# Mamba block, then top-6 mixture of experts with a shared expert

A Trainium2 kernel in raw Bass, and a series of changes to it. Each change is traced through the code, then its result is given.

The kernel runs three phases over 16 blocks of 256 rows: a Mamba block with routing, 64 routed experts, and a shared expert with the weighted sum of the routed rows. Each engine has its own program, and `pipeline` staggers the stages of an item over successive turns: the first and last turns are unrolled and the middle ones run in a loop two turns at a time. Engines are ordered by semaphores alone: `need` waits for a count of a given item, and `start` gives each such semaphore a credit of two items. Pool gathers the rows of each expert and scatters the results with indirect DMAs in four main tiles. An expert with more than 512 rows takes a further branch, `tail`, of two more tiles with its own semaphores.

## The inputs

The reference program's inputs, by name, type and shape:

~~~text
L0_attn_x: float32 [16, 256, 256]
L0_attn_in_proj_w: float32 [1288, 256]
L0_attn_conv_w: float32 [768, 4]
L0_attn_conv_b: float32 [768]
L0_attn_dt_bias: float32 [8]
L0_attn_A_log: float32 [8]
L0_attn_D: float32 [8]
L0_attn_norm_w: float32 [512]
L0_attn_out_proj_w: float32 [256, 512]
L0_ffn_gate_w: float32 [64, 256]
L0_ffn_w_gate: float32 [64, 176, 256]
L0_ffn_w_up: float32 [64, 176, 256]
L0_ffn_w_down: float32 [64, 256, 176]
L0_ffn_sh_gate: float32 [352, 256]
L0_ffn_sh_up: float32 [352, 256]
L0_ffn_sh_down: float32 [256, 352]
~~~

## The kernel

This version passes the check below. Parts that the changes do not touch are left out, as marked.

~~~python
from contextlib import ExitStack
import numpy as np
import concourse.bass as bass
from concourse import mybir
FP32 = mybir.dt.float32
BF16 = mybir.dt.bfloat16
I32 = mybir.dt.int32
U32 = mybir.dt.uint32
ALU = mybir.AluOpType
ACT = mybir.ActivationFunctionType
AX = mybir.AxisListType
P = 128
NB, SEQ, DM = 16, 256, 256
NT = NB * SEQ
TPB = SEQ // P
KD = DM // P
DI, DS, NH, HD, KW = 512, 128, 8, 64, 4
CD = DI + 2 * DS
CT = CD // P
XT = DI // P
CB, CC = XT, XT + 1
DIN = 2 * DI + 2 * DS + NH
NE, TOPK, FE, FS = 64, 6, 176, 352
CAP = 2 * ((NT * TOPK + NE - 1) // NE)
CAPT = CAP // P
MAIN = 4
MR = MAIN * P
EXTRA = CAPT - MAIN
F1 = FE - P
UO = 64
GW = 2 * P + UO + F1
FT = (FS + P - 1) // P
F2 = FS - (FT - 1) * P
NSLOT = NE * CAP
NQ = NE * CAPT // P
SKIP = 1 << 20
EPS = 1e-5
PER = dict(
# ... lines 39 to 51 left out
ROUND = {name: k for per in PER.values() for name, k in per.items()}
CREDIT = 2
def build(nc, T):
    ctx = ExitStack()
    with ctx:
        def sb(name, shape, dt=FP32, stack=ctx):
            return stack.enter_context(nc.sbuf_tensor(name, shape, dt))
        def sem(name):
            return ctx.enter_context(nc.semaphore(name))
        def pair(name):
            return [sem(name + "0"), sem(name + "1")]
        S = {name: sem(name) for name in ROUND}
# ... lines 64 to 88 left out
        def sa(name, shape, dt=FP32):
            return sb(name, shape, dt, pa)
# ... lines 91 to 120 left out
        BT = sa("BT", [P, P])
        M = sa("M", [P, TPB, NH, P])
# ... lines 123 to 143 left out
        def sbb(name, shape, dt=FP32):
            return sb(name, shape, dt, pb)
# ... lines 146 to 151 left out
        hid = [sbb(f"hid{i}", [P, 2, MR]) for i in range(2)]
        eo = [sbb(f"eo{i}", [P, MAIN, DM]) for i in range(2)]
        t_xg, t_out = sbb("t_xg", [P, DM]), sbb("t_out", [P, DM])
        t_xgT, t_sg, t_hd = (sbb(n, [P, 2, P]) for n in "t_xgT t_sg t_hd".split())
# ... lines 156 to 163 left out
        bank = [ctx.enter_context(nc.psum_tensor(f"bank{i}", [P, 512], FP32)) for i in range(8)]
        h_dram = nc.dram_tensor("h_rows", [NT, DM], FP32, kind="Internal").ap()
        table = nc.dram_tensor("slot_table", [NSLOT, 2], FP32, kind="Internal").ap()
        y_rows = nc.dram_tensor("y_rows", [NT * TOPK, DM], FP32, kind="Internal").ap()
        def start(eng, which):
            for name, k in PER[which].items():
                eng.sem_inc(S[name], CREDIT * k)
        def hold(eng):
            if eng is nc.gpsimd:
                eng.sem_inc(tick_pool, 1)
            elif eng is nc.sync:
                eng.sem_inc(tick_sp, 1)
        def hold_dve(i):
            if not isinstance(i, int):
                nc.vector.sem_inc(tick_dve, 1)
        def wait(eng, s, value):
            if isinstance(value, int) and value == 0:
                return
            eng.wait_ge(s, value)
            if not isinstance(value, int):
                hold(eng)
        def need(eng, name, i, n=None):
            if isinstance(i, int) and i < 0:
                return
            k = ROUND[name]
            wait(eng, S[name], i * k + ((k if n is None else n) + CREDIT * k))
        def pipeline(eng, items, lags, work, peel=0):
            lo = max(lags) + max(lags) % 2 + peel
            hi = items + min(lags)
            hi -= (hi - lo) % 2
            def at(m, par, n=None):
                out = []
                for lag in lags:
                    q = par - lag
                    on = n is None or 0 <= n - lag < items
                    out.append((m * 2 + q, m + q // 2, q % 2) if on else None)
                return out
            for n in range(min(lags), lo):
                work(*at(n // 2, n % 2, n))
            with eng.Fori(lo // 2, hi // 2) as m:
                for par in range(2):
                    work(*at(m, par))
            for n in range(hi, items + max(lags)):
                work(*at(n // 2, n % 2, n))
        def phase_a_over(eng):
            eng.wait_ge(cnt_sb, 3)
            for q in range(2):
                eng.wait_ge(sc_table[q], NB // 2 * TPB * TOPK * 16)
                eng.wait_ge(st_h[q], (NB // 2 + 1) * 16)
        block = ctx.enter_context(nc.Block())
        @block.sync
        def _(sp):
            for q in range(2):
                sp.sem_inc(st_h[q], 16)
            sp.dma_start(x_all[:, 0:TPB * DM].rearrange("p (t d) -> p t d", d=DM),
                         T["x"][0:SEQ].rearrange("(t p) d -> p t d", p=P)).then_inc(ld_x0, 16)
            sp.dma_start(hpar[:], T["hpar"][None, :, :].to_broadcast([P, 3, NH])).then_inc(ld_small, 16)
            sp.dma_start(convp[:], T["convp"]).then_inc(ld_small, 16)
            sp.dma_start(normw[:], T["normw"]).then_inc(ld_small, 16)
            sp.dma_start(wo[:], T["wo"]).then_inc(ld_small, 16)
            sp.dma_start(wg[:], T["wg"]).then_inc(ld_small, 16)
            sp.dma_start(win[:], T["win"]).then_inc(ld_w, 16)
            sp.dma_start(x_all[:, TPB * DM:].rearrange("p (t d) -> p t d", d=DM),
                         T["x"][SEQ:].rearrange("(t p) d -> p t d", p=P)).then_inc(ld_x1, 16)
            sp.dma_start(wsu[:], T["wsu"]).then_inc(ld_c, 16)
            sp.dma_start(wsd[:], T["wsd"]).then_inc(ld_c, 16)
            sp.wait_ge(const_pool, 2)
            sp.dma_start(table.rearrange("(p s) c -> p s c", p=P), table0[:]).then_inc(st_table, 16)
            def load_expert(e, m, par):
                need(sp, "e_D_ps", e - 2)
                need(sp, "e_tail", e - 2)
                sp.dma_start(we[par][:], T["we"][bass.ts(e, P), :]).then_inc(ld_we[par], 16)
                sp.dma_start(we1[par][0:F1, :], T["we1"][bass.ts(e, F1), :]).then_inc(ld_we[par], 16)
            load_expert(0, 0, 0)
            load_expert(1, 0, 1)
            def store_h(b):
                if b:
                    need(sp, "b_hn", b[0])
                    sp.dma_start(h_dram[bass.ts(b[0], SEQ), :].rearrange("(t p) d -> p t d", p=P), h[:]
                                 ).then_inc(st_h[b[2]], 16)
            pipeline(sp, NB, [1], store_h)
            phase_a_over(sp)
            sp.dma_start(tab[:], table.rearrange("(q g s) c -> g q s c", g=P, s=P)).then_inc(ld_table, 16)
            most = sp.value_load(cnt_i[0:1, NE:NE + 1])
            with sp.If(most > CAP):
                sp.dma_start(y_rows.rearrange("(p r) d -> p r d", p=P),
                             zero_row[:, None, :].to_broadcast([P, NT * TOPK // P, DM])).then_inc(y_zero, 16)
                sp.wait_ge(y_zero, 16)
                sp.sem_inc(tick_sp, 1)
# ... lines 253 to 256 left out
            def load_y(b, m, par):
                need(sp, "s_acc", b - 2, 12)
                sp.dma_start(yb[par][:], y_rows[bass.ts(b, SEQ * TOPK), :].rearrange(
                    "(t p k) d -> p t k d", p=P, k=TOPK)).then_inc(ld_y[par], 16)
            def store_out(b, m, par):
                need(sp, "s_out", b)
                sp.dma_start(T["out"][bass.ts(b, SEQ), :].rearrange("(t p) d -> p t d", p=P), fin[par][:]
                             ).then_inc(st_out[par], 16)
            for q in range(2):
                sp.wait_ge(sc_y[q], NE // 2 * MAIN * 16)
            sp.wait_ge(y_ready, 1)
            sp.wait_ge(const_pool, 6)
            load_y(0, 0, 0)
            load_y(1, 0, 1)
            with sp.Fori(1, NB // 2) as m:
                for par in range(2):
                    store_out(m * 2 + par - 2, m - 1, par)
                    load_y(m * 2 + par, m, par)
            for b in range(NB - 2, NB):
                store_out(b, b // 2, b % 2)
            for q in range(2):
                sp.wait_ge(st_out[q], (NB // 2 + 1) * 16)
        @block.gpsimd
        def _(pool):
# ... lines 281 to 310 left out
            def scatter_slots(c, t):
                for k in range(t * TOPK, (t + 1) * TOPK):
                    pool.indirect_dma_start(
                        table, bass.IndirectOffsetOnAxis(ap=slot_i[c[2]][:, k:k + 1], axis=0),
                        pay[c[2]][:, k, :], None, bounds_check=NSLOT - 1, oob_is_err=False
                    ).then_inc(sc_table[c[2]], 16)
            def rows(a, b, c):
                if a:
# ... lines 319 to 349 left out
                if c:
                    scatter_slots(c, 1)
            pipeline(pool, NB, [0, 1, 2], rows)
            phase_a_over(pool)
            for i in range(2):
# ... lines 355 to 360 left out
            def gather(e, m, par):
                need(pool, "e_T_ps", e - 2)
                wait(pool, ga_x[par], m * (MAIN * 16))
                pool.tensor_copy(g_idx[par][:], tok_idx[:, bass.ds(e * CAPT, MAIN)]).then_inc(S["e_gidx"], 1)
                need(pool, "e_gidx", e)
                for j in range(MAIN):
                    pool.indirect_dma_start(
                        xg[par][:, j, :], None, h_dram,
                        bass.IndirectOffsetOnAxis(ap=g_idx[par][:, j:j + 1], axis=0),
                        bounds_check=NT - 1, oob_is_err=False).then_inc(ga_x[par], 16)
            def scatter(e, m, par):
                wait(pool, sc_y[par], m * (MAIN * 16))
                pool.tensor_copy(s_idx[par][:], row_idx[:, bass.ds(e * CAPT, MAIN)]).then_inc(S["e_sidx"], 1)
                need(pool, "e_sidx", e)
                need(pool, "e_eoa", e)
                need(pool, "e_eov", e)
                for j in range(MAIN):
                    pool.indirect_dma_start(
                        y_rows, bass.IndirectOffsetOnAxis(ap=s_idx[par][:, j:j + 1], axis=0),
                        eo[par][:, j, :], None, bounds_check=NT * TOPK - 1, oob_is_err=False
                    ).then_inc(sc_y[par], 16)
            def tail(e):
                n = pool.value_load(cnt_i[0:1, bass.ds(e, 1)])
                with pool.If(n > MR):
                    r = pool.snap(tails)
                    for j in range(EXTRA):
                        i = r * EXTRA + j
                        if j:
                            wait(pool, t_sc, i * 16)
                        pool.tensor_copy(t_i[:, 0:1], tok_idx[:, bass.ds(e * CAPT + (MAIN + j), 1)])
                        pool.tensor_copy(t_i[:, 1:2], row_idx[:, bass.ds(e * CAPT + (MAIN + j), 1)]).then_inc(t_idx, 1)
                        wait(pool, t_idx, i + 1)
                        pool.indirect_dma_start(t_xg[:], None, h_dram,
                                                bass.IndirectOffsetOnAxis(ap=t_i[:, 0:1], axis=0),
                                                bounds_check=NT - 1, oob_is_err=False).then_inc(t_ga, 16)
                        wait(pool, t_eo, i + 1)
                        pool.indirect_dma_start(y_rows, bass.IndirectOffsetOnAxis(ap=t_i[:, 1:2], axis=0),
                                                t_out[:], None, bounds_check=NT * TOPK - 1, oob_is_err=False
                                                ).then_inc(t_sc, 16)
                    wait(pool, t_sc, (r * EXTRA + EXTRA) * 16)
                    pool.reg_add(tails, tails, 1)
                pool.sem_inc(tick_pool, 1)
            def expert_rows(g, d):
                if g:
                    gather(*g)
                if d:
                    scatter(*d)
                    tail(d[0])
            pipeline(pool, NE, [0, 3], expert_rows, peel=2)
            pool.sem_inc(const_pool, 1)
            def finish(b):
                if b:
                    need(pool, "s_acc", b[0], 18)
                    pool.tensor_tensor(c_rs[:], c_ve[:], neghalf[:], ALU.pow).then_inc(S["s_rs"], 1)
                    wait(pool, st_out[b[2]], (b[1] + 1) * 16)
                    for t in range(TPB):
                        need(pool, "s_acc", b[0], 19 + t)
                        pool.tensor_tensor(fin[b[2]][:, t], cn[:, t], x_all[:, bass.ts(b[0] * TPB + t, DM)],
                                           ALU.add).then_inc(S["s_out"], 1)
            pipeline(pool, NB, [1], finish)
        @block.tensor
        def _(pe):
            start(pe, "tensor")
            def mm(out, lhsT, rhs, first=True, last=True):
                return nc.tensor.matmul(out, lhsT, rhs, start=first, stop=last)
            def rotate(out, in_):
                return nc.tensor.transpose(out, in_, ident[:])
# ... lines 428 to 431 left out
            def mamba(a, b, c):
                if b:
                    B = xbc[b[2]]
# ... lines 435 to 456 left out
                if a:
                    need(pe, "a_norm", a[0])
                    need(pe, "b_st", a[0] - 2)
                    for k in range(KD):
                        for t in range(TPB):
                            last = rotate(bank[0][:, k * SEQ + t * P:k * SEQ + (t + 1) * P],
                                          xn[:, t, bass.ts(k, P)])
                    last.then_inc(S["a_xT_ps"], 1)
                if c:
                    need(pe, "b_hn", c[0])
                    if a:
                        need(pe, "a_xT", a[0])
                    else:
                        need(pe, "b_st", c[0])
                    for k in range(KD):
                        for t in range(TPB):
                            last = rotate(bank[0][:, k * SEQ + t * P:k * SEQ + (t + 1) * P],
                                          h[:, t, bass.ts(k, P)])
                    last.then_inc(S["c_hT_ps"], 1)
                if a:
                    need(pe, "a_xT", a[0])
                    need(pe, "b_dif", a[0] - 1)
                    for k in range(CT):
# ... lines 480 to 560 left out
            def gate_up(par, out, xT_, cols):
                for k, (at, n) in enumerate(((0, P), (P, P), (2 * P, UO + F1))):
                    for d in range(KD):
                        last = mm(out(k)[0:n], we[par][:, d * GW + at:d * GW + at + n], xT_[:, d, cols],
                                  d == 0, d == KD - 1)
                    yield last
            def down(par, out, hd, cols):
                mm(out, hd[:, 0, cols], we[par][:, KD * GW:], True, False)
                return mm(out, hd[:, 1, cols], we1[par][:], False, True)
            def expert(t, g, d):
                if t:
                    wait(pe, ga_x[t[2]], (t[1] + 1) * (MAIN * 16))
                    need(pe, "e_xTa", t[0] - 1)
                    need(pe, "e_xTv", t[0] - 1)
# ... lines 575 to 578 left out
                if g:
                    wait(pe, ld_we[g[2]], (g[1] + 1) * 32)
                    need(pe, "e_xTa", g[0])
                    need(pe, "e_xTv", g[0])
# ... lines 583 to 586 left out
                if d:
# ... lines 588 to 590 left out
                    for j in range(MAIN):
                        last = down(d[2], bank[5 + j // 2][:, bass.ts(j % 2, DM)], hid[d[2]], bass.ts(j, P))
                        if j % 2:
                            last.then_inc(S["e_D_ps"], 1)
                    n = pe.value_load(cnt_i[0:1, bass.ds(d[0], 1)])
                    with pe.If(n > MR):
                        r = pe.snap(tails)
                        for j in range(EXTRA):
# ... lines 599 to 608 left out
                            down(d[2], bank[7][:, 0:DM], t_hd, slice(0, P)).then_inc(t_D_ps, 1)
                        pe.wait_ge(t_eo, r * EXTRA + EXTRA)
                        pe.reg_add(tails, tails, 1)
                    pe.sem_inc(S["e_tail"], 1)
# ... lines 613 to 617 left out
            def shared(u, d):
                if u:
                    o = 3 * u[2]
                    need(pe, "s_hid", u[0] - 2)
                    cols = bass.ts(u[0], SEQ)
                    for k, parts in enumerate((((0, P), (P, P)), ((FS, P), (FS + P, P)),
                                               ((2 * P, F2), (FS + 2 * P, F2)))):
                        for i, (at, n) in enumerate(parts):
                            for dd in range(KD):
                                last = mm(bank[o + k][0:n, bass.ts(i, SEQ)], wsu[:, dd, at:at + n],
                                          hT_all[:, dd, cols], dd == 0, dd == KD - 1)
                        last.then_inc(S["s_U_ps"], 1)
                if d:
                    need(pe, "s_hid", d[0])
                    need(pe, "s_acc", d[0] - 2, 3)
                    for t in range(TPB):
                        for f in range(FT):
                            n = P if f < FT - 1 else F2
                            last = mm(bank[6 + d[2]][:, bass.ts(t, DM)], s_hd[0:n, f, bass.ts(t, P)],
                                      wsd[0:n, f, :], f == 0, f == FT - 1)
                    last.then_inc(S["s_D_ps"], 1)
            pipeline(pe, NB, [0, 1], shared)
        @block.scalar
        def _(act):
# ... lines 642 to 645 left out
            f(expA[:], hpar[:, 1, :], ACT.Exp).then_inc(const_act, 1)
            def mamba(a, b, c):
                if b:
                    act.preload_act_table_set("natural_log_exp_and_others")
# ... lines 650 to 672 left out
                if a:
                    need(act, "a_act", a[0] - 1)
                    for k in range(CT):
                        if k % 2 == 0:
                            need(act, "a_xbc_ps", a[0], k + 2)
                        f(acc[:, k, :], bank[2 + k // 2][:, bass.ts(k % 2, SEQ)], ACT.Identity,
                          bias=convp[:, k, KW:KW + 1], scale=convp[:, k, KW - 1:KW]).then_inc(S["a_conv0"], 1)
                    need(act, "b_yg", a[0] - 2)
                    for t in range(TPB):
# ... lines 682 to 686 left out
                if b:
                    need(act, "b_st_ps", b[0])
                    need(act, "b_yo_ps", b[0] - 1)
                    f(state[:], bank[0][:], ACT.Copy).then_inc(S["b_st"], 1)
                    need(act, "b_ms", b[0] - 1)
                    for t in range(TPB):
# ... lines 693 to 699 left out
                    for t in range(TPB):
                        need(act, "b_yT_ps", b[0], t + 1)
                        f(yT[:, t], bank[7 if t == 0 else 1][:], ACT.Copy).then_inc(S["b_yT"], 1)
                act.preload_act_table_set("natural_log_exp_and_others")
                if a:
# ... lines 705 to 711 left out
                if c:
                    need(act, "c_top", c[0], 7)
                    need(act, "c_slot", c[0] - 1)
                    for t in range(TPB):
                        f(e64[:, t], lg[:, t], ACT.Exp, bias=nmx[:, t:t + 1], accum_out=esum[:, t:t + 1]
                          ).then_inc(S["c_exp"], 1)
                        f(e6[:, t], mx[:, t, 0:TOPK], ACT.Exp, bias=nmx[:, t:t + 1]).then_inc(S["c_exp"], 1)
            pipeline(act, NB, [0, 1, 2], mamba)
            phase_a_over(act)
            tails = act.alloc_register("act_tails")
            act.reg_mov(tails, 0)
            def expert(t, g, d):
                if t:
                    need(act, "e_T_ps", t[0], 1)
# ... lines 726 to 733 left out
                if d:
                    need(act, "e_D_ps", d[0], 1)
                    wait(act, sc_y[d[2]], d[1] * (MAIN * 16))
                    f(eo[d[2]][:, 0:2, :].rearrange("p j d -> p (j d)"), bank[5][:], ACT.Copy
                      ).then_inc(S["e_eoa"], 1)
                    n = act.value_load(cnt_i[0:1, bass.ds(d[0], 1)])
                    with act.If(n > MR):
                        r = act.snap(tails)
                        for j in range(EXTRA):
                            i = r * EXTRA + j
                            act.wait_ge(t_T_ps, i + 1)
                            f(t_xgT[:].rearrange("p k s -> p (k s)"), bank[7][:, 0:KD * P], ACT.Copy).then_inc(t_xT, 1)
                            act.wait_ge(t_G_ps, i + 1)
                            f(t_sg[:, 0, :], bank[7][:, 0:P], ACT.Silu).then_inc(t_silu, 1)
                            f(t_sg[0:F1, 1, :], bank[7][0:F1, 2 * P:3 * P], ACT.Silu).then_inc(t_silu, 1)
                            act.wait_ge(t_D_ps, i + 1)
                            f(t_out[:], bank[7][:, 0:DM], ACT.Copy).then_inc(t_eo, 1)
                        act.reg_add(tails, tails, 1)
                    act.nop()
            pipeline(act, NE, [1, 2, 3], expert, peel=2)
            def shared(u):
                if u:
                    o = 3 * u[2]
                    need(act, "s_hid", u[0] - 1)
                    need(act, "s_U_ps", u[0], 1)
                    f(s_sg[:, 0:2, :].rearrange("p k s -> p (k s)"), bank[o][:], ACT.Silu).then_inc(S["s_silu"], 1)
                    need(act, "s_U_ps", u[0])
                    f(s_sg[0:F2, 2, :], bank[o + 2][0:F2, 0:SEQ], ACT.Silu).then_inc(S["s_silu"], 1)
            pipeline(act, NB, [0], shared)
        @block.vector
        def _(dve):
# ... lines 765 to 768 left out
            dve.wait_ge(const_act, 1)
            v.tensor_scalar(negA[:], expA[:], -1.0, None, ALU.mult).then_inc(const_dve, 1)
            v.tensor_copy(Dx[:], hpar[:, 2, :][:, :, None].to_broadcast([P, NH, HD])).then_inc(const_dve, 1)
            for k in range(XT):
                v.tensor_scalar(wo[:, k, :], wo[:, k, :], normw[:, k:k + 1], None, ALU.mult).then_inc(const_dve, 1)
            v.memset(cnt[:], 0.0).then_inc(const_dve, 1)
            v.memset(cnt16[:], 0.0).then_inc(const_dve, 1)
            dve.wait_ge(const_dve, 4 + XT)
            dve.wait_ge(ld_x0, 16)
            def moments(name, n, src, st, mv, ve):
                item, base = name
                hold_dve(base)
                for t in range(TPB):
                    v.bn_stats(out=st[:, t, :], in_=src(t)).then_inc(S[item], 1)
                need(dve, item, base, n + 2)
                hold_dve(base)
                for t in range(TPB):
                    v.bn_aggr(out=mv[:, t, :], in_=st[:, t, :]).then_inc(S[item], 1)
                need(dve, item, base, n + 4)
                v.tensor_scalar(ve[:], mv[:, :, 1], EPS, None, ALU.add).then_inc(S[item], 1)
            def bc(ap, n):
                shape = list(ap.shape) + [n]
                return ap[(slice(None),) * len(ap.shape) + (None,)].to_broadcast(shape)
            def heads(ap):
                return ap.rearrange("p (h d) -> p h d", h=NH)
            def mamba(a, b, c):
# ... lines 795 to 800 left out
                if b:
# ... lines 802 to 805 left out
                    v.tensor_tensor(Gm[:], bank[1][:, 0:TPB * P].rearrange("p (t l) -> p t l", t=TPB),
                                    tri[:, None, :].to_broadcast([P, TPB, P]), ALU.mult).then_inc(S["b_small"], 1)
                    v.tensor_copy(cum[:].rearrange("p t h -> p (t h)"), bank[1][:, 256:272]).then_inc(S["b_small"], 1)
                    v.tensor_copy(BT[:], bank[1][:, 384:512]).then_inc(S["b_small"], 1)
# ... lines 810 to 829 left out
                                        ).then_inc(S["b_xdt"], 1)
                    need(dve, "b_exp", b[0], 3)
                    need(dve, "b_xdt", b[0], 1)
                    v.tensor_tensor(heads(xw[:]), heads(xdt[:, 0]), bc(wleft[:], HD), ALU.mult
                                    ).then_inc(S["b_xdt"], 1)
                if a:
                    for s in range(1, KW):
                        for k in range(CT):
                            if s == 1:
                                if k % 2 == 0:
                                    need(dve, "a_conv0", a[0], k + 2)
                            else:
                                need(dve, "a_conv", a[0], (s - 2) * CT + k + 1)
                            v.scalar_tensor_tensor(
                                out=acc[:, k, s:], in0=bank[2 + k // 2][:, k % 2 * SEQ:(k % 2 + 1) * SEQ - s],
                                scalar=convp[:, k, KW - 1 - s:KW - s], in1=acc[:, k, s:],
                                op0=ALU.mult, op1=ALU.add).then_inc(S["a_conv"], 1)
                    need(dve, "a_dt_ps", a[0])
                    need(dve, "a_dt", a[0] - 1)
                    v.tensor_tensor(dtx[:], bank[0][:, 0:TPB * NH].rearrange("p (t h) -> p t h", t=TPB),
# ... lines 850 to 862 left out
                    need(dve, "b_y", b[0], 3)
                    v.tensor_tensor(yg[:, 1], bank[1][:], yoff[:], ALU.add).then_inc(S["b_y"], 1)
                if c:
                    need(dve, "c_lg_ps", c[0])
                    need(dve, "c_exp", c[0] - 1)
                    need(dve, "c_slot", c[0] - 1)
                    need(dve, "c_pos_ps", c[0] - 1)
                    v.tensor_copy(lg[:].rearrange("p t e -> p (t e)"), bank[6][:, 0:TPB * NE]).then_inc(S["c_top"], 1)
                    need(dve, "c_top", c[0], 1)
                    hold_dve(c[0])
                    for t in range(TPB):
                        v.max(mx[:, t, :], lg[:, t, :]).then_inc(S["c_top"], 1)
                    need(dve, "c_top", c[0], 3)
                    hold_dve(c[0])
                    for t in range(TPB):
                        v.max_index(ix[:, t, :], mx[:, t, :], lg[:, t, :]).then_inc(S["c_top"], 1)
                    v.tensor_scalar(nmx[:], mx[:, :, 0], -1.0, None, ALU.mult).then_inc(S["c_top"], 1)
                    need(dve, "c_top", c[0], 5)
                    v.tensor_copy(ixf[:], ix[:, :, 0:TOPK]).then_inc(S["c_top"], 1)
                    need(dve, "c_top", c[0], 7)
                    v.tensor_tensor(oh[:], iota_e[:, None, None, :].to_broadcast([P, TPB, TOPK, NE]),
                                    bc(ixf[:], NE), ALU.is_equal).then_inc(S["c_top"], 1)
                    need(dve, "c_top", c[0], 8)
# ... lines 886 to 888 left out
                if a:
                    need(dve, "a_sp", a[0])
                    need(dve, "b_xdt", a[0] - 2)
                    need(dve, "b_cum_ps", a[0] - 2)
                    v.scalar_tensor_tensor(out=dt[a[2]][:], in0=dtx[:], scalar=0.0, in1=dtl[:], op0=ALU.max,
                                           op1=ALU.add).then_inc(S["a_dt"], 1)
                    need(dve, "a_dt", a[0], 1)
                    v.tensor_tensor(dA[a[2]][:], dt[a[2]][:], negA[:, None, :].to_broadcast([P, TPB, NH]),
                                    ALU.mult).then_inc(S["a_dt"], 1)
                if b:
# ... lines 899 to 901 left out
                if c:
                    def nth(n):
                        need(dve, "c_slot", c[0], n)
                    def done(ins):
                        ins.then_inc(S["c_slot"], 1)
                    need(dve, "c_pos_ps", c[0])
                    done(v.tensor_tensor(sel[:], oh[:], bank[6][:, 2 * NE:4 * NE].rearrange(
                        "p (t e) -> p t e", t=TPB)[:, :, None, :].to_broadcast([P, TPB, TOPK, NE]), ALU.mult))
                    done(v.tensor_tensor(cnt[:], cnt[:], chosen[:, 0, :], ALU.add))
                    nth(1)
# ... lines 912 to 922 left out
                    done(v.tensor_tensor(p6[:], e6[:], bc(rsum[:], TOPK), ALU.mult))
                    done(v.tensor_scalar(fits[:], pk[:], float(CAP), None, ALU.is_lt))
                    nth(9)
                    done(v.tensor_reduce(out=s6[:], in_=p6[:], axis=AX.X, op=ALU.add))
                    wait(dve, sc_table[c[2]], c[1] * (TPB * TOPK * 16))
                    done(v.tensor_tensor(slot_i[c[2]][:].rearrange("p (t k) -> p t k", t=TPB), slot[:], over[:],
                                         ALU.add))
                    nth(11)
                    done(v.tensor_scalar(s6e[:], s6[:], 1e-20, None, ALU.add))
                    done(v.tensor_tensor(pay[c[2]][:], pay[1 - c[2]][:], step_pay[:], ALU.add))
                    nth(13)
# ... lines 934 to 939 left out
                if b:
                    need(dve, "b_rms", b[0])
                    need(dve, "b_out_ps", b[0])
                    for t in range(TPB):
                        v.tensor_scalar(ao[:, t], bank[5][:, bass.ts(t, DM)], rms[:, t:t + 1], None, ALU.mult
                                        ).then_inc(S["b_ao"], 1)
                    need(dve, "b_ao", b[0], 2)
# ... lines 947 to 950 left out
                                        ALU.subtract, ALU.mult).then_inc(S["b_aon"], 1)
                    need(dve, "b_x1", b[0])
                    moments(("b_h", b[0]), 0, lambda t: x_all[:, bass.ts(b[0] * TPB + t, DM)], h_st, h_mv, h_ve)
                    need(dve, "b_hrs", b[0])
                    need(dve, "c_hT_ps", b[0] - 1)
                    wait(dve, st_h[1 - b[2]], (b[1] + (1 if b[2] == 0 else 2)) * 16)
                    for t in range(TPB):
                        v.tensor_scalar(h[:, t], x_all[:, bass.ts(b[0] * TPB + t, DM)], h_mv[:, t, 0:1],
                                        h_rst[:, t:t + 1], ALU.subtract, ALU.mult).then_inc(S["b_hn"], 1)
            pipeline(dve, NB, [0, 1, 2], mamba, peel=2)
            dve.wait_ge(cnt_ps, 1)
            v.tensor_copy(cnt_i[:, 0:NE], bank[0][:, 0:NE]).then_inc(cnt_sb, 1)
            v.tensor_reduce(out=cnt[:, 0:1], in_=bank[0][:, 0:NE], axis=AX.X, op=ALU.max).then_inc(cnt_sb, 1)
            dve.wait_ge(cnt_sb, 2)
            v.tensor_copy(cnt_i[:, NE:NE + 1], cnt[:, 0:1]).then_inc(cnt_sb, 1)
            phase_a_over(dve)
            dve.wait_ge(tab_ps, 2 * NQ)
            for q in range(NQ):
                v.tensor_copy(tok_idx[:, bass.ts(q, P)], bank[0][:, bass.ts(q, P)]).then_inc(tab_sb, 1)
# ... lines 970 to 972 left out
            dve.reg_mov(tails, 0)
            def expert(t, g, d):
                if t:
                    need(dve, "e_T_ps", t[0])
                    need(dve, "e_G_ps", t[0] - 2)
                    v.tensor_copy(xgT[t[2]][:, 1, :], bank[1][:]).then_inc(S["e_xTv"], 1)
                if g:
                    need(dve, "e_D_ps", g[0] - 2)
                    need(dve, "e_G_ps", g[0])
                    need(dve, "e_silu", g[0], 1)
# ... lines 983 to 987 left out
                if d:
                    need(dve, "e_D_ps", d[0])
                    wait(dve, sc_y[d[2]], d[1] * (MAIN * 16))
                    v.tensor_copy(eo[d[2]][:, 2:4, :].rearrange("p j d -> p (j d)"), bank[6][:]
                                  ).then_inc(S["e_eov"], 1)
                    n = dve.value_load(cnt_i[0:1, bass.ds(d[0], 1)])
                    with dve.If(n > MR):
                        r = dve.snap(tails)
                        for j in range(EXTRA):
                            i = r * EXTRA + j
                            dve.wait_ge(t_silu, (i + 1) * 2)
                            v.tensor_tensor(t_hd[:, 0, :], t_sg[:, 0, :], bank[7][:, P:2 * P], ALU.mult
                                            ).then_inc(t_hid, 1)
                            v.tensor_tensor(t_hd[0:F1, 1, :], t_sg[0:F1, 1, :], bank[7][UO:UO + F1, 2 * P:3 * P],
                                            ALU.mult).then_inc(t_hid, 1)
                        dve.reg_add(tails, tails, 1)
                    dve.nop()
            pipeline(dve, NE, [1, 2, 3], expert, peel=2)
            def shared(u, d):
                if u:
                    o = 3 * u[2]
                    need(dve, "s_D_ps", u[0] - 1)
                    need(dve, "s_U_ps", u[0])
                    need(dve, "s_silu", u[0])
                    v.tensor_tensor(s_hd[:, 0:2, :].rearrange("p k s -> p (k s)"),
                                    s_sg[:, 0:2, :].rearrange("p k s -> p (k s)"), bank[o + 1][:], ALU.mult
                                    ).then_inc(S["s_hid"], 1)
                    v.tensor_tensor(s_hd[0:F2, 2, :], s_sg[0:F2, 2, :], bank[o + 2][0:F2, SEQ:2 * SEQ], ALU.mult
                                    ).then_inc(S["s_hid"], 1)
                if d:
                    def nth(n):
                        need(dve, "s_acc", d[0], n)
                    def done(ins):
                        ins.then_inc(S["s_acc"], 1)
                    need(dve, "s_acc", d[0] - 1)
                    done(v.tensor_copy(wb[:].rearrange("p t k -> p (t k)"),
                                       w_all[:, bass.ts(d[0], TPB * TOPK)]))
                    nth(1)
                    wait(dve, ld_y[d[2]], (d[1] + 1) * 16)
                    need(dve, "s_D_ps", d[0])
                    for k in range(TOPK):
                        for t in range(TPB):
                            if k:
                                nth(2 * k + t)
                            prev = cacc[:, t] if k else bank[6 + d[2]][:, bass.ts(t, DM)]
                            done(v.scalar_tensor_tensor(out=cacc[:, t], in0=yb[d[2]][:, t, k, :],
                                                        scalar=wb[:, t, k:k + 1], in1=prev,
                                                        op0=ALU.mult, op1=ALU.add))
                    nth(13)
                    moments(("s_acc", d[0]), 13, lambda t: cacc[:, t], c_st, c_mv, c_ve)
                    need(dve, "s_rs", d[0])
                    need(dve, "s_out", d[0] - 1)
                    for t in range(TPB):
                        done(v.tensor_scalar(cn[:, t], cacc[:, t], c_mv[:, t, 0:1], c_rs[:, t:t + 1],
                                             ALU.subtract, ALU.mult))
            pipeline(dve, NB, [0, 1], shared)
def kernel(**inputs):
# ... lines 1045 to 1047 left out
    def on_partitions(a):
        return np.ascontiguousarray(a.reshape(-1, P, a.shape[-1]).transpose(1, 0, 2))
# ... lines 1050 to 1070 left out
    T = {n: nc.dram_tensor("in_" + n, a.shape, mybir.dt.from_np(a.dtype), kind="ExternalInput").ap()
         for n, a in arrays.items()}
    T["out"] = nc.dram_tensor("out", (NT, DM), FP32, kind="ExternalOutput").ap()
# ... lines 1074 to 1077 left out
~~~

## The check

Each version is built for the chip and then run in the instruction-level simulator with its race detector on. The run must end, and the outputs must be finite and agree with the reference within bounds. A version can fail by a data race (a PSUM bank conflict among them), a semaphore race, a deadlock, NaN or inf, wrong values, a read of memory that it has not written, or a refusal by the build. The simulator fills memory that was never written with NaN and refuses most reads of bytes that still belong to an earlier tile.

## Change 1, to the kernel above

~~~diff
--- before.py
+++ after.py
@@ -385,8 +385,7 @@
                     r = pool.snap(tails)
                     for j in range(EXTRA):
                         i = r * EXTRA + j
-                        if j:
-                            wait(pool, t_sc, i * 16)
+                        wait(pool, t_sc, i * 16)
                         pool.tensor_copy(t_i[:, 0:1], tok_idx[:, bass.ds(e * CAPT + (MAIN + j), 1)])
                         pool.tensor_copy(t_i[:, 1:2], row_idx[:, bass.ds(e * CAPT + (MAIN + j), 1)]).then_inc(t_idx, 1)
                         wait(pool, t_idx, i + 1)
@@ -406,7 +405,7 @@
                 if d:
                     scatter(*d)
                     tail(d[0])
-            pipeline(pool, NE, [0, 3], expert_rows, peel=2)
+            pipeline(pool, NE, [0, 3], expert_rows)
             pool.sem_inc(const_pool, 1)
             def finish(b):
                 if b:
@@ -750,7 +749,7 @@
                             f(t_out[:], bank[7][:, 0:DM], ACT.Copy).then_inc(t_eo, 1)
                         act.reg_add(tails, tails, 1)
                     act.nop()
-            pipeline(act, NE, [1, 2, 3], expert, peel=2)
+            pipeline(act, NE, [1, 2, 3], expert)
             def shared(u):
                 if u:
                     o = 3 * u[2]
@@ -957,7 +956,7 @@
                     for t in range(TPB):
                         v.tensor_scalar(h[:, t], x_all[:, bass.ts(b[0] * TPB + t, DM)], h_mv[:, t, 0:1],
                                         h_rst[:, t:t + 1], ALU.subtract, ALU.mult).then_inc(S["b_hn"], 1)
-            pipeline(dve, NB, [0, 1, 2], mamba, peel=2)
+            pipeline(dve, NB, [0, 1, 2], mamba)
             dve.wait_ge(cnt_ps, 1)
             v.tensor_copy(cnt_i[:, 0:NE], bank[0][:, 0:NE]).then_inc(cnt_sb, 1)
             v.tensor_reduce(out=cnt[:, 0:1], in_=bank[0][:, 0:NE], axis=AX.X, op=ALU.max).then_inc(cnt_sb, 1)
~~~

The change makes `tail` wait on `t_sc` at every `j`, and drops `peel=2` from the pool and act expert pipelines and from dve's `mamba` pipeline. Two things are to be checked: whether the waits that dve's first loop turn makes for item -1, such as `c_exp` and `c_slot`, ask only for counts already given, and whether `t_sc` reaches `i * 16` from scatters issued before that wait.

`pipeline(dve, NB, [0, 1, 2], mamba)` now has `lo` 2, so the first loop turn holds items 2, 1 and 0 for `a`, `b` and `c`. There `c[0] - 1` is an expression, and `need` does not skip it. Its value for item -1 is -k + k + 2k, which is 2k. Act adds four to `c_exp` per item, so that value is 8, and `start` gives `CREDIT * k`, also 8. `c_slot` and `c_pos_ps` likewise come to 2k, so the credit meets all three.

Pool's and act's expert loops start at turn 4, whose first items are 1 to 4, all of them real.

In `tail`, each scatter adds 16 to `t_sc`, and r earlier tails have issued 2r of them. At `j` 0 the wait asks for 32r, the number for which the previous tail's last wait already asked; with r 0 it asks for 0. At `j` 1 it asks for 16 more, which the scatter of `j` 0 gives. Each value comes from scatters issued before its wait.

Verdict: it passes the check.

Result: the version passed the check.

## Change 2, to the kernel above

~~~diff
--- before.py
+++ after.py
@@ -385,8 +385,7 @@
                     r = pool.snap(tails)
                     for j in range(EXTRA):
                         i = r * EXTRA + j
-                        if j:
-                            wait(pool, t_sc, i * 16)
+                        wait(pool, t_sc, i * 16)
                         pool.tensor_copy(t_i[:, 0:1], tok_idx[:, bass.ds(e * CAPT + (MAIN + j), 1)])
                         pool.tensor_copy(t_i[:, 1:2], row_idx[:, bass.ds(e * CAPT + (MAIN + j), 1)]).then_inc(t_idx, 1)
                         wait(pool, t_idx, i + 1)
~~~

The change removes the `if j:` guard in `tail`, so that pool waits for `t_sc` at `i * 16` before every rewrite of `t_i`, the first of each tail included. Two things are to be checked: whether at `j` equal to 0 the value `i * 16` is reached by scatters of earlier tails alone, and whether every earlier DMA that reads `t_i` has finished when it is rewritten.

`EXTRA` is 6 - 4 = 2, so a tail issues two scatters, and each adds 16 to `t_sc`. `tails` grows by one at the end of each tail, so r counts the tails already run. At `j` 0, `i` is 2r and the wait asks for 32r. The 2r scatters of the earlier tails give exactly 32r, and the previous tail ended on `wait(pool, t_sc, (r * EXTRA + EXTRA) * 16)` for that same number. In the first tail the value is 0. The added wait therefore passes where it stands.

`t_i` is read by the gather, from column 0, and by the scatter, from column 1. At step `i` exactly `i` scatters have been issued, so `i * 16` is their full sum and all of them have finished. Each gather precedes `wait(pool, t_eo, i + 1)` in its own step. Act gives that `t_eo` only after `t_T_ps`, `t_G_ps` and `t_D_ps` of the step, when the gathered rows have passed through the expert. The change removes no wait, so both readers are finished before the copies rewrite `t_i`.

Verdict: it passes the check.

Result: the version passed the check.

## Change 3, on top of change 2

~~~diff
--- before.py
+++ after.py
@@ -385,7 +385,7 @@
                     r = pool.snap(tails)
                     for j in range(EXTRA):
                         i = r * EXTRA + j
-                        wait(pool, t_sc, i * 16)
+                        wait(pool, t_sc, (i + 1) * 16)
                         pool.tensor_copy(t_i[:, 0:1], tok_idx[:, bass.ds(e * CAPT + (MAIN + j), 1)])
                         pool.tensor_copy(t_i[:, 1:2], row_idx[:, bass.ds(e * CAPT + (MAIN + j), 1)]).then_inc(t_idx, 1)
                         wait(pool, t_idx, i + 1)
@@ -396,7 +396,7 @@
                         pool.indirect_dma_start(y_rows, bass.IndirectOffsetOnAxis(ap=t_i[:, 1:2], axis=0),
                                                 t_out[:], None, bounds_check=NT * TOPK - 1, oob_is_err=False
                                                 ).then_inc(t_sc, 16)
-                    wait(pool, t_sc, (r * EXTRA + EXTRA) * 16)
+                    wait(pool, t_sc, (r * EXTRA + (EXTRA + 1)) * 16)
                     pool.reg_add(tails, tails, 1)
                 pool.sem_inc(tick_pool, 1)
             def expert_rows(g, d):
@@ -405,7 +405,7 @@
                 if d:
                     scatter(*d)
                     tail(d[0])
-            pipeline(pool, NE, [0, 3], expert_rows, peel=2)
+            pipeline(pool, NE, [0, 3], expert_rows)
             pool.sem_inc(const_pool, 1)
             def finish(b):
                 if b:
~~~

The change raises both `t_sc` waits in `tail` by 16 and drops `peel=2` from pool's `expert_rows` pipeline. Two things are to be checked: whether pool's loop over `expert_rows`, started two turns earlier, still waits for the right counts of `ga_x` and `sc_y`, and whether `t_sc` can reach `(i + 1) * 16` before the scatter of step `i` is issued.

`pipeline(pool, NE, [0, 3], expert_rows)` has `lo` 4. At `m` 2 and `par` 0 it gathers item 4 and scatters item 1. `ga_x[0]` is asked for 2 * 64 = 128, which items 0 and 2 give with four DMAs of 16 each; `sc_y[1]` is asked for 0. At `par` 1 the items are 5 and 2: `ga_x[1]` is asked for 128 from items 1 and 3, and `sc_y[0]` for 64 from item 0. These counts match.

In the first tail, r is 0 and the first step has `i` 0. Its wait asks for 16 while `t_sc` is 0. The scatter that would add 16 stands later in the same step, behind this wait, so pool stops there.

The step's gather is behind the wait too. Act therefore gets no `t_T_ps` and gives no `t_eo`; pe stays before `pe.wait_ge(t_eo, r * EXTRA + EXTRA)` and never reaches its `e_tail` increment, for which sp waits. The closing wait, 48 against 32, is unreachable as well, but it lies behind the first. Nothing moves again.

Verdict: it deadlocks.

Result: the version deadlocked.

~~~text
DeadlockException: Deadlock detected!
simulate(): machine quiescent with 39 timeline(s) still parked — deadlock:
  core 0 I-171: parked on SemWait { wait: SyncWait { sync_type: semaphore, id: 118, ant_name: Some("e_tail"), wait_mode: sem_ge_reg, wait_value: None, wait_reg: Some("SP_tmp_168") }, receive_overhead_ns: 0 }
  core 0 I-2302: parked on DeviceAcquire { device: Engine { engine: PE, component: WAIT_STAGE }, role: OTHER, parts: DeviceParts { mask: 65535, mode: 0 } }
  core 0 I-2302: parked on SemWait { wait: SyncWait { sync_type: semaphore, id: 204, ant_name: Some("t_ga"), wait_mode: sem_ge_reg, wait_value: None, wait_reg: Some("PE_tmp_2299") }, receive_overhead_ns: 29 }
  core 0 I-2303: parked on DeviceAcquire { device: Engine { engine: PE, component: WAIT_STAGE }, role: OTHER, parts: DeviceParts { mask: 65535, mode: 0 } }
[cut]
~~~

## Change 4, on top of change 1

~~~diff
--- before.py
+++ after.py
@@ -187,8 +187,8 @@
                 return
             k = ROUND[name]
             wait(eng, S[name], i * k + ((k if n is None else n) + CREDIT * k))
-        def pipeline(eng, items, lags, work, peel=0):
-            lo = max(lags) + max(lags) % 2 + peel
+        def pipeline(eng, items, lags, work):
+            lo = max(lags) + max(lags) % 2
             hi = items + min(lags)
             hi -= (hi - lo) % 2
             def at(m, par, n=None):
@@ -230,7 +230,6 @@
             sp.wait_ge(const_pool, 2)
             sp.dma_start(table.rearrange("(p s) c -> p s c", p=P), table0[:]).then_inc(st_table, 16)
             def load_expert(e, m, par):
-                need(sp, "e_D_ps", e - 2)
                 need(sp, "e_tail", e - 2)
                 sp.dma_start(we[par][:], T["we"][bass.ts(e, P), :]).then_inc(ld_we[par], 16)
                 sp.dma_start(we1[par][0:F1, :], T["we1"][bass.ts(e, F1), :]).then_inc(ld_we[par], 16)
@@ -1001,7 +1000,7 @@
                                             ALU.mult).then_inc(t_hid, 1)
                         dve.reg_add(tails, tails, 1)
                     dve.nop()
-            pipeline(dve, NE, [1, 2, 3], expert, peel=2)
+            pipeline(dve, NE, [1, 2, 3], expert)
             def shared(u, d):
                 if u:
                     o = 3 * u[2]
~~~

The change removes the `peel` parameter from `pipeline`, so that dve's `expert` loop starts two turns earlier, and removes the `e_D_ps` wait from `load_expert`. Two things are to be checked: whether the increment of `e_tail` comes only after the `down` matmuls have finished reading `we[par]` and `we1[par]`, and whether the waits in dve's first `expert` loop turn match the counts then due.

`load_expert` for e overwrites `we[par]` and `we1[par]`, last used by expert e - 2. Their last main readers on pe are the `down` matmuls of the four `j` steps, which stream `we[par][:, KD * GW:]` and `we1[par][:]`. Completion of those reads is carried by `last.then_inc(S["e_D_ps"], 1)`. `e_tail` comes from `pe.sem_inc(S["e_tail"], 1)`, after a `value_load` and a branch. For an expert with at most 512 rows the branch is not taken, and pe waits for nothing in between.

The Trainium skill's page "PSUM — Partial Sum Buffer" says that a sequencer instruction waits only until earlier instructions are dispatched. `e_tail` can thus be counted while the matmuls of `j` 3 still read `we[par]`. Its wait is the one left in `load_expert`, so sp may start the DMA over those bytes.

Dve's `expert` loop starts at turn 4 with items 3, 2 and 1. It asks for `e_G_ps` of 1 and 2 and `e_D_ps` of 0 and 1, all real items, and `sc_y[1]` at 0. That place holds; the overwrite of the weights is an unordered write.

Verdict: it fails with a data race.

Result: the version failed with a data race.

~~~text
RaceCondition: Single-core race (core 0)
WRITE(we0) without proper synchronization with prior op READ(we0) which is PE instruction #1666, but this WRITE is only synchronized with PE instructions through #1645. The current op is SDMA packets on HWDGE queue of SP (qSPDynamicHW) engines 0,1,2,3,4,5,6,7,8,9,10,11,12,13,14,15 (#32 on engine 0).
Prior Instruction I-2150 :  PE Matmult out=[dt.float32@bank6_set+256:[[512, 128], [1, 256]]] in=[dt.float32@we0_set+736:[[992, 128], [1, 256]], dt.float32@hid0_set+384:[[1024, 128], [1, 128]]] start_tensor_calc=True stop_tensor_calc=False tile_size=(128, 128) tile_position=(0, 0) 
[cut]
~~~

## Change 5, on top of change 1

~~~diff
--- before.py
+++ after.py
@@ -187,8 +187,8 @@
                 return
             k = ROUND[name]
             wait(eng, S[name], i * k + ((k if n is None else n) + CREDIT * k))
-        def pipeline(eng, items, lags, work, peel=0):
-            lo = max(lags) + max(lags) % 2 + peel
+        def pipeline(eng, items, lags, work):
+            lo = max(lags) + max(lags) % 2
             hi = items + min(lags)
             hi -= (hi - lo) % 2
             def at(m, par, n=None):
@@ -385,7 +385,8 @@
                     r = pool.snap(tails)
                     for j in range(EXTRA):
                         i = r * EXTRA + j
-                        wait(pool, t_sc, i * 16)
+                        if j:
+                            wait(pool, t_sc, i * 16)
                         pool.tensor_copy(t_i[:, 0:1], tok_idx[:, bass.ds(e * CAPT + (MAIN + j), 1)])
                         pool.tensor_copy(t_i[:, 1:2], row_idx[:, bass.ds(e * CAPT + (MAIN + j), 1)]).then_inc(t_idx, 1)
                         wait(pool, t_idx, i + 1)
@@ -1001,7 +1002,7 @@
                                             ALU.mult).then_inc(t_hid, 1)
                         dve.reg_add(tails, tails, 1)
                     dve.nop()
-            pipeline(dve, NE, [1, 2, 3], expert, peel=2)
+            pipeline(dve, NE, [1, 2, 3], expert)
             def shared(u, d):
                 if u:
                     o = 3 * u[2]
~~~

The change removes the `peel` parameter from `pipeline`, so that dve's `expert` loop starts two turns earlier, and lets `tail` skip its `t_sc` wait when `j` is 0. Two things are to be checked: whether every wait in dve's first `expert` loop turn asks for a count then due, and whether the last scatter of the previous tail has finished with `t_i` when `j` is 0.

With lags 1, 2 and 3, `lo` is 3 + 1 = 4 and `hi` is 65 - 1 = 64, so dve's first `expert` loop turn has `m` 2 and `par` 0. `at` gives `t` item 3, `g` item 2 and `d` item 1 with `d[1]` 0. The waits ask for `e_T_ps` of 3, `e_G_ps` of 1 and 2, `e_D_ps` of 0 and 1, and the first `e_silu` of 2. No item is negative, so `need` computes the value that the unrolled form of this turn computes. `wait(dve, sc_y[d[2]], d[1] * (MAIN * 16))` asks for 0, which holds at once. Every count is the one due.

In `tail`, two scatters add 32 to `t_sc`. Before `pool.reg_add(tails, tails, 1)` pool waits for `(r * EXTRA + EXTRA) * 16`, the sum of all scatters issued so far. The next tail, at `j` 0, starts behind that wait, so the last scatter has finished with `t_i`. At `j` 1 the guard lets the wait for `i * 16` through, and it covers the scatter of `j` 0.

Verdict: it passes the check.

Result: the version passed the check.

## Change 6, to the kernel above

~~~diff
--- before.py
+++ after.py
@@ -406,7 +406,7 @@
                 if d:
                     scatter(*d)
                     tail(d[0])
-            pipeline(pool, NE, [0, 3], expert_rows, peel=2)
+            pipeline(pool, NE, [0, 3], expert_rows)
             pool.sem_inc(const_pool, 1)
             def finish(b):
                 if b:
@@ -957,7 +957,7 @@
                     for t in range(TPB):
                         v.tensor_scalar(h[:, t], x_all[:, bass.ts(b[0] * TPB + t, DM)], h_mv[:, t, 0:1],
                                         h_rst[:, t:t + 1], ALU.subtract, ALU.mult).then_inc(S["b_hn"], 1)
-            pipeline(dve, NB, [0, 1, 2], mamba, peel=2)
+            pipeline(dve, NB, [0, 1, 2], mamba)
             dve.wait_ge(cnt_ps, 1)
             v.tensor_copy(cnt_i[:, 0:NE], bank[0][:, 0:NE]).then_inc(cnt_sb, 1)
             v.tensor_reduce(out=cnt[:, 0:1], in_=bank[0][:, 0:NE], axis=AX.X, op=ALU.max).then_inc(cnt_sb, 1)
~~~

The change drops `peel=2` from pool's `expert_rows` pipeline and dve's `mamba` pipeline, so that each loop starts two turns earlier. Two things are to be checked: whether the waits on `c_exp`, `c_slot` and `c_pos_ps` for item -1 in dve's first loop turn are met by increments made beforehand, and whether pool's loop gathers and scatters each expert once with matching `ga_x` and `sc_y` counts.

Dve's `mamba` loop now has `lo` 2. At `m` 1 and `par` 0, `a`, `b` and `c` are items 2, 1 and 0, so `need` gets `c[0] - 1` as an expression of value -1 and does not skip it. The value is `i * k` + k + `CREDIT * k`, that is -k + k + 2k = 2k. For `c_exp`, with four increments per item, it is 8. `start` adds `CREDIT * k` to each semaphore, which is the same 2k, for `c_slot` and `c_pos_ps` as well. The waits on `a[0] - 2` and `b[0] - 1` concern item 0. For item -1 the first turn thus asks for no more than the credit.

Pool's `lo` is 4 and `hi` 64. Turns 0 to 3 gather experts 0 to 3 and scatter 0; the loop gathers 4 to 63 and scatters 1 to 60; turns 64 to 66 scatter 61 to 63. Each expert occurs once. `at` gives `m` as the number of earlier items of that parity, and each of them adds 4 * 16 = 64, so `m * (MAIN * 16)` is exactly what `ga_x` and `sc_y` have been due to receive.

Verdict: it passes the check.

Result: the version passed the check.

## Change 7, on top of change 5

~~~diff
--- before.py
+++ after.py
@@ -385,8 +385,7 @@
                     r = pool.snap(tails)
                     for j in range(EXTRA):
                         i = r * EXTRA + j
-                        if j:
-                            wait(pool, t_sc, i * 16)
+                        wait(pool, t_sc, i * 16)
                         pool.tensor_copy(t_i[:, 0:1], tok_idx[:, bass.ds(e * CAPT + (MAIN + j), 1)])
                         pool.tensor_copy(t_i[:, 1:2], row_idx[:, bass.ds(e * CAPT + (MAIN + j), 1)]).then_inc(t_idx, 1)
                         wait(pool, t_idx, i + 1)
@@ -836,8 +835,7 @@
                     for s in range(1, KW):
                         for k in range(CT):
                             if s == 1:
-                                if k % 2 == 0:
-                                    need(dve, "a_conv0", a[0], k + 2)
+                                need(dve, "a_conv0", a[0], k + 1)
                             else:
                                 need(dve, "a_conv", a[0], (s - 2) * CT + k + 1)
                             v.scalar_tensor_tensor(
@@ -869,11 +867,9 @@
                     need(dve, "c_pos_ps", c[0] - 1)
                     v.tensor_copy(lg[:].rearrange("p t e -> p (t e)"), bank[6][:, 0:TPB * NE]).then_inc(S["c_top"], 1)
                     need(dve, "c_top", c[0], 1)
-                    hold_dve(c[0])
                     for t in range(TPB):
                         v.max(mx[:, t, :], lg[:, t, :]).then_inc(S["c_top"], 1)
                     need(dve, "c_top", c[0], 3)
-                    hold_dve(c[0])
                     for t in range(TPB):
                         v.max_index(ix[:, t, :], mx[:, t, :], lg[:, t, :]).then_inc(S["c_top"], 1)
                     v.tensor_scalar(nmx[:], mx[:, :, 0], -1.0, None, ALU.mult).then_inc(S["c_top"], 1)
~~~

The change makes the `t_sc` wait unconditional, has dve wait for `a_conv0` at `k + 1` for each `k`, and removes two `hold_dve` calls around `v.max` and `v.max_index`. Two things are to be checked: whether act is done with `bank[2 + k // 2]` when dve reads it, and whether both instructions of each `v.max` and `v.max_index` pair stay ordered behind the `c_top` wait.

`bank[2 + k // 2]` holds two values of `k`: for `k` 0 and 1 it is `bank[2]`, columns 0 to 255 and 256 to 511, on all 128 partitions. Act reads them one after the other and adds one to `a_conv0` after each. Dve at `s` 1 and `k` 0 now waits for one increment of the item, and then reads `bank[2]` as `in0`. That increment shows that act's read for `k` 0 is done; act's read for `k` 1 of the same bank may be running. Nothing orders the two reads.

The Trainium skill's page "PSUM — Partial Sum Buffer" states that two engines on one bank and quadrant collide, two reads at disjoint columns included, and that the data read can be wrong. The fault is thus real on the chip.

The two `hold_dve` calls stood between a `c_top` wait and a pair. The same page calls VectorE's queue strict FIFO, so the second `v.max` or `v.max_index` stays behind the first and its wait. That place holds. The bank conflict arises in turn 0, before any `c` item.

Verdict: it fails with a data race.

Result: the version failed with a data race.

~~~text
PsumBankConflict: PSUM bank conflict (core 0): DVE READ(bank2) and the earlier Activation READ(bank2) both use PSUM bank 2, partitions 0-31, and nothing orders them: the earlier instruction is Activation instruction #4 and engine DVE is only synchronized with Activation instructions through #3. Two engines may not access one 2048-byte PSUM bank within the same 32-partition quadrant at the same time, reads included and whether or not their bytes overlap (here partitions 0-127 on Activation and 0-127 on DVE): the bank is one single-ported RAM per partition and the hardware does not arbitrate. On trn2 the NEFF runs to completion and NRT reports TRAINIUM_NC_ERROR_TYPE_PSUM_COLLISION (NRT_EXEC_COMPLETED_WITH_ERR, code 1004), a colliding read can return corrupted data and a colliding Activation or DVE write is mostly dropped; measured for every pairing of a PE write, an Activation read or write and a DVE read or write in one block, clean across quadrants and across banks. Order the two with a semaphore wait, or put them on different banks. (neuron-cc's scheduler fences such pairs, in a pass concourse does not run; Tile serializes the accesses to each PSUM bank.)
[cut]
~~~
